# A change to a kernel

A Trainium2 kernel in raw Bass. Each change is traced through the code before it is run; then its result is given, and at the end why.

## The inputs

From the reference program:

~~~python
kernel_name = 'mk_flamingo_gated_d4_seqx_r8_2cd954'
~~~

The reference program's inputs, by name, type and shape:

~~~text
x: float32 [32, 64, 256]
ctx_2048: float32 [32, 64, 256]
mask_BxS2_bk0: bool [32, 64]
g_xattn: float32 [4]
g_ffn: float32 [4]
L0_ffn_gate_w: float32 [8, 256]
L0_ffn_w1: float32 [8, 256, 176]
L0_ffn_w3: float32 [8, 256, 176]
L0_ffn_w2: float32 [8, 176, 256]
L0_ffn_sw1: float32 [256, 352]
L0_ffn_sw3: float32 [256, 352]
L0_ffn_sw2: float32 [352, 256]
L1_xattn_Wq: float32 [256, 256]
L1_xattn_Wg: float32 [256, 256]
L1_xattn_bg: float32 [256]
L1_xattn_Wkv: float32 [512, 256]
L1_xattn_Wo: float32 [256, 256]
L1_ffn_router_w: float32 [8, 256]
L1_ffn_gate_w: float32 [8, 512, 256]
L1_ffn_up_w: float32 [8, 512, 256]
L1_ffn_down_w: float32 [8, 256, 512]
L2_xattn_Wq: float32 [256, 256]
L2_xattn_Wk: float32 [64, 256]
L2_xattn_Wv: float32 [64, 256]
L2_xattn_Wfc: float32 [256, 256]
L2_xattn_bfc: float32 [256]
L2_ffn_W1: float32 [7, 256, 256]
L2_ffn_Wg: float32 [7, 256, 256]
L2_ffn_W2: float32 [7, 256, 256]
L2_ffn_Ws1: float32 [256, 256]
L2_ffn_Wsg: float32 [256, 256]
L2_ffn_Ws2: float32 [256, 256]
L2_ffn_gate_w: float32 [256, 7]
L2_ffn_gate_b: float32 [7]
L2_ffn_biases: float32 [7]
L3_xattn_decay: float32 []
L3_xattn_W_in: float32 [256, 256]
L3_xattn_b_in: float32 [256]
L3_xattn_W_out: float32 [256, 256]
L3_xattn_b_out: float32 [256]
L3_xattn_gamma: float32 [256]
L3_xattn_beta: float32 [256]
L3_ffn_w1: float32 [1024, 256]
L3_ffn_w2: float32 [256, 1024]
~~~

## The kernel

This version passes the check below. Parts that the changes do not touch are left out, as marked.

~~~python
from contextlib import ExitStack
import numpy as np
import concourse.bass as bass
from concourse import mybir
ACT = mybir.ActivationFunctionType
ALU = mybir.AluOpType
AX = mybir.AxisListType
F32 = mybir.dt.float32
F32R = mybir.dt.float32r
BF16 = mybir.dt.bfloat16
U8 = mybir.dt.uint8
ds = bass.ds
# ... lines 13 to 35 left out
def build_program(nc, io):
    ctx = ExitStack()
    with ctx:
# ... lines 39 to 51 left out
        xn = sb("xn", [P, BT, D])
# ... lines 53 to 95 left out
        def hold(eng, s, value):
            eng.wait_ge(s, value)
            eng.sem_inc(passed, 1)
# ... lines 99 to 107 left out
        weight.loaded, weight.turned, weight.ready = sems("weight", "loaded turned ready")
        weight_counts = [(0, 0, 0)]
        def count_weights(loaded, turned, ready):
            was = Names()
            was.loaded, was.turned, was.ready = weight_counts[-1]
            weight_counts.append((was.loaded + loaded, was.turned + turned, was.ready + ready))
# ... lines 114 to 188 left out
            def scalar(act, i, at=0):
                for c in range(DC):
                    act.wait_ge(n.tp, (n.first_tp + i) * DC + c + 1)
                    to = flat(xhi[:, c:c + 1, ds(i * BLK, BLK)]) if parts is None else parts[:, c, :]
                    act.activation(to, bank[at + c][:, :], ACT.Copy).then_inc(n.hi, 1)
# ... lines 194 to 202 left out
        def make_scan():
# ... lines 204 to 218 left out
            def scalar(act):
                act.wait_ge(scan.loaded, 16)
                act.activation(decay, decay, ACT.Sigmoid).then_inc(scan.keep, 1)
# ... lines 222 to 247 left out
            scan.vector_steps = (vector_powers, vector_series, vector_weights)
# ... lines 249 to 263 left out
        def layer0_attention(before, done):
# ... lines 265 to 286 left out
            def gpsimd(pool):
# ... lines 288 to 308 left out
                pool.memset(raw[:, :], 0.0).then_inc(gated_sems[2], 1)
# ... lines 310 to 314 left out
            def scalar(act):
                scalar_in(act, 0, 0)
                def step(t, k):
                    j = k % 2
                    if inside(t - 2):
                        act.wait_ge(s.probT_ps, t - 1)
                        act.activation(probT[:, j, :], TURN[j][:, 0:P], ACT.Copy).then_inc(s.probT, 1)
                    if inside(t + 1):
                        scalar_in(act, t + 1, k + 1)
                    if inside(t):
                        act.wait_ge(s.soft, t * SOFT + SOFT)
                        act.activation(prob[:, j, :], score[:, j, :], ACT.Exp, bias=neg_max[:, j:j + 1],
                                       accum_out=total[:, k:k + 1]).then_inc(s.exp, 1)
                over_tiles(act, step)
# ... lines 329 to 388 left out
                def step(t, k):
                    j = k % 2
                    if inside(t + 1):
                        tensor_in(pe, t + 1, (k + 1) % RING)
                    if inside(t):
                        hold(pe, s.inT, t + 1)
                        if not isinstance(t, int) or t >= 2:
                            hold(pe, s.soft, t * SOFT - 2 * SOFT + 1)
                        for c in range(DC):
                            mm = pe.matmul(SCORE[j][:, 0:P], inT[:, j, c, :], inT[:, j, DC + c, :], start=c == 0, stop=c == DC - 1)
                        mm.then_inc(s.score_ps, 1)
                    if inside(t - 1):
                        hold(pe, s.exp, t)
                        pe.transpose(TURN[1 - j][:, 0:P], prob[:, 1 - j, :], ident[:, :]).then_inc(s.probT_ps, 1)
                    if inside(t - 2):
                        hold(pe, s.probT, t - 1)
                        if not inside(t):
                            hold(pe, done, t - 3)
                        pe.matmul(OUT[j][:, 0:D], probT[:, j, :], flat(context[:, ds(t - 2, 1), :]), start=True, stop=True).then_inc(s.out, 1)
# ... lines 408 to 411 left out
        def make_router(name, use, lay, scratch, lead, experts, top, gate, w_rows, dram_w, dram_b=None, dram_bias=None):
# ... lines 413 to 415 left out
            E = experts
# ... lines 417 to 488 left out
            def scalar_last(act):
                act.wait_ge(r.soft, use + 1)
                act.activation(prob, r.logits, ACT.Exp).then_inc(r.exp, 1)
# ... lines 492 to 494 left out
            def vector_lead(dve):
                links.append(linker(dve, r.chain, chain0))
                if lead:
                    links[0](dve.tensor_scalar(flat(r.shares[:, 0:lead, :]), ones[:, 0:lead * TILES], gate, None, ALU.mult))
# ... lines 499 to 535 left out
            r.vector_lead = vector_lead
            r.vector_steps = (vector_soft, vector_prob, vector_compare, vector_ties, vector_rank, vector_shares)
# ... lines 538 to 541 left out
        def make_entry(norm, router, quant=None):
# ... lines 543 to 557 left out
            def scalar(act):
                for i in range(BLOCKS + 2):
                    if i < BLOCKS:
                        norm.scalar(act, i, i % 2 * DC)
                        if quant:
                            quant.scalar(act, i)
                    if i >= 2:
                        router.scalar_keep(act, i - 2)
                    if 1 <= i <= BLOCKS:
                        router.scalar_logits(act, i - 1)
            def tensor(pe):
                for i in range(BLOCKS + 2):
# ... lines 570 to 573 left out
                    if i >= 2:
                        router.tensor_turn(pe, i - 2)
                    if 1 <= i <= BLOCKS:
                        router.tensor_logits(pe, norm, i - 1)
            n.vector, n.gpsimd, n.scalar, n.tensor = vector, gpsimd, scalar, tensor
            return n
        gated_sems = sems("gated", "raw raw_free zeroed whi wlo w_free up1 up2 silu hid ahi alo down shares acc")
        gated_counts = [(0, 0, 0, 0, 0)]
        def gated_experts(name, sublayer, split, turn, gate, before, done, experts, top, router_args, chunks, outputs, groups, load, up_width, down_chunks, more_steps=()):
# ... lines 583 to 586 left out
            router = make_router(name, split, lay, (flat(xn), flat(ctx_sb)), per, experts, top, gate, *router_args)
            norm = make_norm(sublayer, split=split, turn=turn)
            entry = make_entry(norm, router)
            steps = router.vector_steps + more_steps
            shares_now = lay(2 * per, TILES)
            s = Names()
            (
                s.raw, s.raw_free, s.zeroed, s.whi, s.wlo, s.w_free, s.up1, s.up2, s.silu, s.hid, s.ahi, s.alo,
                s.down, s.shares, s.acc
            ) = gated_sems
# ... lines 597 to 604 left out
            was.raw, was.groups, was.units, was.shares, was.accs = gated_counts[-1]
            gated_counts.append((was.raw + groups * 16 * NL, was.groups + groups, was.units + groups * UNITS,
# ... lines 607 to 615 left out
            raw_ready = (s.zeroed, 1) if was.groups == 0 else (weight.turned, weight_counts[-1][1])
            def sync(sp):
                router.sync(sp)
                sp.wait_ge(*raw_ready)
                def group(n):
                    sp.wait_ge(s.raw_free, was.groups + n + 1)
# ... lines 622 to 627 left out
            def gpsimd(pool):
                if was.groups == 0:
                    pool.sem_inc(s.raw_free, 1)
                pool.wait_ge(*before)
                router.gpsimd(pool)
                entry.gpsimd(pool)
                def split_low(n, slot):
# ... lines 635 to 638 left out
                    pool.sem_inc(s.raw_free, 1)
# ... lines 640 to 654 left out
            def scalar_group(act, n, slot, more, routing=False):
                for u in range(UNITS):
# ... lines 657 to 663 left out
                    if u == 1 and routing:
                        router.scalar_last(act)
                    if u == NC and more:
                        split_high(act, n + 1, 1 - slot)
            def scalar(act):
                split_high(act, 0, 0)
                entry.scalar(act)
                scalar_group(act, 0, 0, True, routing=True)
                over_groups(act, lambda n, slot, more: scalar_group(act, n, slot, more))
            def vector_group(dve, n, slot, routing=False):
                dve.wait_ge(s.acc, was.accs + n * ACCS + 2)
                dve.tensor_copy(shares_now[:, slot * per:(slot + 1) * per, :], router.shares[:, ds(n * per, per), :]).then_inc(s.shares, 1)
# ... lines 676 to 711 left out
            def vector(dve):
                dve.wait_ge(*before)
                router.vector_weights(dve)
                router.vector_lead(dve)
                entry.vector(dve)
                if was.groups == 0:
                    dve.sem_inc(s.hid, 2)
                    dve.sem_inc(s.acc, 2)
# ... lines 720 to 722 left out
                dve.sem_inc(done, TILES)
# ... lines 724 to 765 left out
            def tensor(pe):
                pe.wait_ge(*before)
                if was.groups == 0:
                    pe.sem_inc(s.w_free, 2)
                    pe.sem_inc(s.down, 2)
                router.tensor_weights(pe)
                entry.tensor(pe)
                pe.wait_ge(router.kept, router.all_kept)
                def group(n, slot):
                    tensor_group(pe, n, slot)
                    pe.wait_ge(s.down, was.units + (n + 1) * UNITS + 2)
                    pe.sem_inc(s.w_free, 1)
# ... lines 778 to 780 left out
        def layer0_experts(before, done):
# ... lines 782 to 805 left out
            return gated_experts("f0", 1, 0, 0, gates[:, 4:5], before, done, EXPERTS, 2, (True, io["L0_ffn_gate_w"]),
# ... lines 807 to 809 left out
                                 more_steps=scan.vector_steps)
        def layer1_attention(before, done):
# ... lines 812 to 836 left out
            was = count_weights(loaded=16 * 5, turned=4, ready=DC * 4)
# ... lines 838 to 840 left out
            def sync(sp):
# ... lines 842 to 844 left out
                sp.wait_ge(*before)
# ... lines 846 to 868 left out
            def scalar(act):
                for j, (_, w, _, n) in enumerate(weights):
                    act.wait_ge(weight.turned, was.turned + j + 1)
                    for c in range(DC):
                        at = c * n * P
                        act.activation(w[:, c, :], bank[j + at // 512][:, at % 512:at % 512 + n * P], ACT.Copy).then_inc(weight.ready, 1)
                scalar_in(act, 0, 0)
                def step(t, k):
                    j = k % 2
                    if inside(t - 2):
                        act.wait_ge(s.attT_ps, t - 1)
                        act.activation(attendedT[:, j, :], OUT[:, 0:D], ACT.Copy).then_inc(s.attT, 1)
                    if inside(t + 1):
                        scalar_in(act, t + 1, k + 1)
                    if inside(t):
                        act.wait_ge(s.keyq_ps, t + 1)
                        act.activation(neg[:, j, :], KEYQ[:, :], ACT.Relu, scale=-1.0).then_inc(s.neg, 1)
                        act.wait_ge(s.neg, t + 1)
                        act.activation(grown[:, j, :], neg[:, j, :], ACT.Exp, scale=-1.0).then_inc(s.grown, 1)
                        act.wait_ge(s.val_ps, t + 1)
                        act.activation(values[:, j, :, 0:P], VAL[:, 0:D].rearrange("p (c e) -> p c e", c=DC), ACT.Copy).then_inc(s.values, 1)
                        act.activation(gate[:, j, :], VAL[:, D:2 * D], ACT.Tanh, scale=0.5).then_inc(s.gate, 1)
                over_tiles(act, step)
            def vector_norm(dve, t, k):
                norm.vector_tile(dve, t, k, xn[:, k, :])
            def vector(dve):
                dve.wait_ge(*before)
# ... lines 896 to 900 left out
                def step(t, k):
# ... lines 902 to 929 left out
                    if inside(t - 2):
                        hold(dve, done, before[1] + t - 1)
# ... lines 932 to 941 left out
            def tensor(pe):
                pe.wait_ge(*before)
                pe.wait_ge(weight.loaded, was.loaded + 16 * 5)
                for j, (_, _, a0, n) in enumerate(weights):
# ... lines 946 to 949 left out
                    tp.then_inc(weight.turned, 1)
# ... lines 951 to 953 left out
                def step(t, k):
# ... lines 955 to 997 left out
                    if inside(t - 1):
                        hold(pe, s.att, t)
                        if not isinstance(t, int) or t >= 2:
                            hold(pe, done, before[1] + t - 1)
# ... lines 1002 to 1006 left out
        quant_sems = sems("quant", "chain scale shifted tp turned")
        def make_quant(use, lay, scratch, dst):
            n = Names()
            n.chain, n.scale, n.shifted, n.tp, n.turned = quant_sems
# ... lines 1011 to 1029 left out
            def tensor(pe, i):
                pe.wait_ge(n.shifted, (n.first + i) * BT + BT)
                if i:
                    pe.wait_ge(n.turned, (n.first + i) * DC)
                for c in range(DC):
                    for k in range(BT):
                        tp = pe.transpose(bank[6 + c][:, k * P:(k + 1) * P], shifted[:, i % 2, k, c * P:(c + 1) * P], ident[:, :])
                tp.then_inc(n.tp, 1)
            def scalar(act, i):
                act.wait_ge(n.tp, n.first + i + 1)
                for c in range(DC):
                    act.activation(dst[:, c, i * BLK:(i + 1) * BLK], bank[6 + c][:, :], ACT.Copy, bias=-MAGIC).then_inc(n.turned, 1)
            n.vector, n.scalar, n.tensor = vector, scalar, tensor
            return n
        whole_sems = sems("whole", "raw size total chain ternary tern shifted w_tp w up relu once prod peak pair rate turned "
                            "wholeT down acc")
        whole_used = Names()
        def layer1_experts(before, done):
            E, I = 8, 512
            IC = I // P
            AHEAD, PEAK_AHEAD, SHIFT_AHEAD = 6, 5, 1
            RING = 8
            RELUS = 4
            TURN_AT = (4, 7, 10)
            SIZE_AT = (0, 2, 5)
            TOTAL_AT = 8
            SCALES_AT = 9
            MAT = I * D // P
            GATE, UP, DOWN = 0, 1, 2
            lay = Layout()
            prod = lay(RING, I)
            router = make_router("f1", 1, lay, (flat(prod[:, 0:2, :]), flat(prod[:, 2:4, :])), 0, E, 2, gates[:, 5:6], True, io["L1_ffn_router_w"])
            norm = make_norm(3, split=1, turn=1)
            xqT = lay(DC, TOK, dt=BF16)
            quant = make_quant(0, lay, flat(prod[:, RING // 2:, :]), xqT)
            entry = make_entry(norm, router, quant)
            step3 = lay(TILES)
            relu, once = lay(RELUS, I), lay(2, I)
            shifted, wholeT = lay(2, I), lay(2, I, dt=BF16)
            up_w = lay(2, 2, DC, I, dt=BF16)
            down_w = lay(2, IC, D, dt=BF16)
            tern = lay(3, MAT, dt=BF16)
            size_sum, mean, per_mean = lay(3), lay(3), lay(3)
            factor, inv = lay(TILES), lay(TILES)
            least, out_factor = lay(2, TILES), lay(2, TILES)
            peak, unit, rate, out_scale = lay(TILES), lay(TILES), lay(TILES), lay(TILES)
            s = Names()
            (
                s.raw, s.size, s.total, s.chain, s.ternary, s.tern, s.shifted, s.w_tp, s.w, s.up, s.relu, s.once,
                s.prod, s.peak, s.pair, s.rate, s.turned, s.wholeT, s.down, s.acc
            ) = whole_sems
            raw_m = [[raw[:, m * MAT:(m + 1) * MAT] for m in range(3)], [flat(v[:, :, :]) for v in (xn, ctx_sb, ctx_in)]]
            unused = flat(whi[:, :, :])[:, 0:3 * MAT].rearrange("p (m k) -> p m k", m=3)
            turn = bank[4][:, :]
            w_turn = bank[5][:, :].bitcast(BF16)
            totals = bank[5][:, 0:3]
            CHAIN = 7
            units = E * TILES
            after = whole_used
            after.tern_signal = s.tern
            after.raw, after.size, after.total, after.chain, after.tern = E * 48, E * 3, E, 2 + E * CHAIN, E * 3 + 3
# ... lines 1091 to 1100 stand in the diff
                        src = io[w][ds(n, 1)].rearrange("o (a p) k -> p (o a) k", p=P)
                        sp.dma_start(raw_m[slot][m].rearrange("p (a k) -> p a k", k=width), src).then_inc(s.raw, 16)
                load(0, 0)
                sp.wait_ge(s.size, 3)
                load(1, 1)
                with sp.Fori(1, E // 2) as i:
                    for slot in range(2):
                        n = 2 * i + slot
                        sp.wait_ge(s.size, n * 3)
                        sp.wait_ge(s.tern, n * 3)
                        load(n, slot)
            def scalar_size(act, n, slot, m):
                act.wait_ge(s.raw, n * 48 + 48)
                if not isinstance(n, int) or n:
                    act.wait_ge(s.size, n * 3 + m)
                act.activation(unused[:, m, :], raw_m[slot][m], ACT.Abs, accum_out=size_sum[:, m:m + 1]).then_inc(s.size, 1)
            def tensor_total(pe, n):
                hold(pe, s.size, n * 3 + 3)
                if not isinstance(n, int) or n:
                    hold(pe, s.w, n * 3)
                pe.matmul(totals, ones[:, :], size_sum, start=True, stop=True).then_inc(s.total, 1)
            def vector_scale(dve, n, slot, op):
                if op == 0:
                    dve.wait_ge(s.total, n + 1)
                dve.wait_ge(s.chain, n * CHAIN + 2 + op)
                of_gate, of_up, of_down = (mean[:, m:m + 1] for m in (GATE, UP, DOWN))
                if op == 0:
                    ins = dve.tensor_scalar(mean, totals, 1.0 / (I * D), QUANT_EPS, ALU.mult, ALU.max)
                elif op == 1:
                    ins = dve.reciprocal(per_mean, mean)
                elif op == 2:
                    ins = dve.tensor_scalar(factor, step3, of_gate, of_gate, ALU.mult, ALU.mult)
                elif op == 3:
                    ins = dve.tensor_scalar(factor, factor, of_up, None, ALU.mult)
                elif op == 4:
                    ins = dve.reciprocal(inv, factor)
                elif op == 5:
                    ins = dve.tensor_scalar(least[:, slot, :], inv, QUANT_EPS / 127, None, ALU.mult)
                else:
                    share = router.shares[:, n, :] if isinstance(n, int) else flat(router.shares[:, ds(n, 1), :])
                    ins = dve.scalar_tensor_tensor(out_factor[:, slot, :], factor, of_down, share, ALU.mult, ALU.mult)
                ins.then_inc(s.chain, 1)
            def ternary(eng, n, slot, m, part):
                w = raw_m[slot][m]
                if part == 0:
                    hold(eng, s.chain, n * CHAIN + 4)
                    eng.tensor_scalar(w, w, per_mean[:, m:m + 1], MAGIC, ALU.mult, ALU.add).then_inc(s.ternary, 1)
                elif part == 1:
                    hold(eng, s.ternary, (n * 3 + m) * 2 + 1)
                    eng.tensor_scalar(tern[:, m, :], w, MAGIC, -1.0, ALU.subtract, ALU.max).then_inc(s.ternary, 1)
                else:
                    hold(eng, s.ternary, (n * 3 + m) * 2 + 2)
                    eng.tensor_scalar(tern[:, m, :], tern[:, m, :], 1.0, None, ALU.min).then_inc(s.tern, 1)
            def tensor_turn(pe, n, m):
                hold(pe, s.tern, n * 3 + m + 4)
                hold(pe, s.w, n * 3 + m + 1)
                rows, cols = (DC, IC) if m == DOWN else (IC, DC)
                for c in range(cols):
                    for a in range(rows):
                        at = (c * rows + a) * P
                        tp = pe.transpose(w_turn[:, at:at + P], tern[:, m, (a * cols + c) * P:(a * cols + c + 1) * P], identb[:, :])
                tp.then_inc(s.w_tp, 1)
            def scalar_weights(act, n, slot, m):
                act.wait_ge(s.w_tp, n * 3 + m + 1)
                to = down_w[:, slot, :, :] if m == DOWN else up_w[:, slot, m, :, :]
                act.activation(flat(to), w_turn, ACT.Copy).then_inc(s.w, 1)
            def scalar_relu(act, n, t):
# ... lines 1168 to 1170 left out
            def scalar_shift(act, n, t):
                U = n * TILES + t
                act.wait_ge(s.rate, n * (TILES // 2) + t // 2 + 1)
                act.wait_ge(s.turned, U + 1)
                act.activation(shifted[:, t % 2, :], prod[:, t % RING, :], ACT.Copy, scale=rate[:, t:t + 1],
                               bias=MAGIC).then_inc(s.shifted, 1)
            def scalar_back(act, n, t):
                act.wait_ge(s.turned, n * TILES + t + 3)
# ... lines 1179 to 1191 left out
                dve.tensor_reduce(peak[:, t:t + 1], prod[:, t % RING, :], AX.X, ALU.max, apply_absolute_value=True).then_inc(s.peak, 1)
            def vector_unit(dve, n, t, slot):
                two = slice(t - 1, t + 1)
                dve.wait_ge(s.peak, n * TILES + t + 1)
                dve.scalar_tensor_tensor(unit[:, two], peak[:, two], 1.0 / 127, least[:, slot, two], ALU.mult, ALU.max).then_inc(s.pair, 1)
            def vector_rate(dve, n, t, slot):
                two = slice(t - 1, t + 1)
                hold(dve, s.pair, (n * (TILES // 2) + t // 2) * 2 + 1)
                dve.reciprocal(rate[:, two], unit[:, two]).then_inc(s.rate, 1)
                dve.tensor_tensor(out_scale[:, two], unit[:, two], out_factor[:, slot, two], ALU.mult).then_inc(s.pair, 1)
            def vector_back(dve, n, t):
                U = n * TILES + t
                dve.wait_ge(s.down, U + 1)
                dve.wait_ge(s.pair, (n * (TILES // 2) + t // 2) * 2 + 2)
                dve.scalar_tensor_tensor(X[:, t, :], bank[6 + t % 2][:, 0:D], out_scale[:, t:t + 1], X[:, t, :],
                                         ALU.mult, ALU.add).then_inc(s.acc, 1)
                if isinstance(n, int) and n == E - 1:
                    dve.wait_ge(s.acc, U + 3)
                    next_stat(dve, t)
            def tensor_up(pe, n, t, slot):
                hold(pe, s.once, n * TILES + t + 1)
                for m in (GATE, UP):
                    for c in range(DC):
                        mm = pe.matmul(bank[2 * m + t % 2][:, :], xqT[:, c, t * P:(t + 1) * P], up_w[:, slot, m, c, :],
                                       start=c == 0, stop=c == DC - 1)
                mm.then_inc(s.up, 1)
            def tensor_turn_tile(pe, n, t):
                hold(pe, s.shifted, n * TILES + t + RING + 1)
                for c in range(IC):
                    tp = pe.transpose(turn[:, c * P:(c + 1) * P], shifted[:, t % 2, c * P:(c + 1) * P], ident[:, :])
                tp.then_inc(s.turned, 1)
            def tensor_down(pe, n, t, slot):
                hold(pe, s.wholeT, n * TILES + t + 1)
                hold(pe, s.acc, n * TILES + t + 1)
                for c in range(IC):
                    mm = pe.matmul(bank[6 + t % 2][:, 0:D], wholeT[:, t % 2, c * P:(c + 1) * P], down_w[:, slot, c, :],
                                   start=c == 0, stop=c == IC - 1)
                mm.then_inc(s.down, 1)
            def over_experts(eng, step):
                with eng.Fori(0, even // 2) as i:
                    for slot in range(2):
                        step(2 * i + slot, slot, True)
                for n in range(even, E):
                    step(n, n % 2, n + 1 < E)
            def another(n):
                return not isinstance(n, int) or n + 2 < E
            def following(n, t, slot, lead):
                return (n, t + lead, slot) if t + lead < TILES else (n + 1, t + lead - TILES, 1 - slot)
            def gpsimd(pool):
                pool.wait_ge(*before)
                router.gpsimd(pool)
                entry.gpsimd(pool)
                pool.sem_inc(s.prod, RELUS)
                for t in range(AHEAD):
                    gpsimd_prod(pool, 0, t)
                def step(n, slot, more):
                    for t in range(TILES):
                        if t + AHEAD < TILES or more:
                            gpsimd_prod(pool, *following(n, t, slot, AHEAD)[0:2])
                        if t < 9 and t % 3 == 0 and more:
# ... lines 1252 to 1264 stand in the diff
                for t in range(AHEAD):
                    scalar_relu(act, 0, t)
                for t in range(SHIFT_AHEAD):
                    scalar_shift(act, 0, t)
                def step(n, slot, more):
                    for t in range(TILES):
                        if t in SIZE_AT and another(n):
                            scalar_size(act, n + 2, slot, SIZE_AT.index(t))
                        if t + SHIFT_AHEAD < TILES or more:
                            scalar_shift(act, *following(n, t, slot, SHIFT_AHEAD)[0:2])
                        if t - 1 in TURN_AT and more:
                            scalar_weights(act, n + 1, 1 - slot, TURN_AT.index(t - 1))
                        scalar_back(act, n, t)
                        if t + AHEAD < TILES or more:
                            scalar_relu(act, *following(n, t, slot, AHEAD)[0:2])
                over_experts(act, step)
            def vector(dve):
                dve.wait_ge(*before)
# ... lines 1283 to 1309 stand in the diff
                        vector_rate(dve, 0, t, 0)
                def step(n, slot, more):
                    for t in range(TILES):
                        if t + AHEAD < TILES or more:
                            vector_once(dve, *following(n, t, slot, AHEAD)[0:2])
                        if (t + PEAK_AHEAD - 1) % 2 and (t + PEAK_AHEAD - 1 < TILES or more):
                            vector_rate(dve, *following(n, t, slot, PEAK_AHEAD - 1))
                        if t + PEAK_AHEAD < TILES or more:
                            vector_peak(dve, *following(n, t, slot, PEAK_AHEAD)[0:2])
                        vector_back(dve, n, t)
                        if (t + PEAK_AHEAD) % 2 and (t + PEAK_AHEAD < TILES or more):
                            vector_unit(dve, *following(n, t, slot, PEAK_AHEAD))
                        if t < 9 and t % 3 and more:
                            ternary(dve, n + 1, 1 - slot, *divmod(t, 3))
                        if t >= SCALES_AT and another(n):
                            vector_scale(dve, n + 2, slot, t - SCALES_AT)
                over_experts(dve, step)
                dve.wait_ge(s.acc, E * TILES + 2)
                dve.sem_inc(done, TILES)
            def tensor(pe):
                pe.wait_ge(*before)
                router.tensor_weights(pe)
                entry.tensor(pe)
                pe.wait_ge(quant.turned, DC * BLOCKS)
                pe.wait_ge(router.kept, router.all_kept)
                tensor_total(pe, 0)
# ... lines 1336 to 1344 stand in the diff
                        if t == TOTAL_AT and another(n):
                            tensor_total(pe, n + 2)
                        tensor_turn_tile(pe, n, t)
                        if t + AHEAD < TILES or more:
                            if t + AHEAD == TILES:
                                hold(pe, s.w, (n + 1) * 3 + 3)
                            tensor_up(pe, *following(n, t, slot, AHEAD))
                        if t == 0:
                            hold(pe, s.w, n * 3 + 4)
                        tensor_down(pe, n, t, slot)
                        if t in TURN_AT and more:
                            if TOTAL_AT < t and another(n):
                                hold(pe, s.chain, (n + 2) * CHAIN + 3)
                            tensor_turn(pe, n + 1, TURN_AT.index(t))
                over_experts(pe, step)
            return sync, gpsimd, scalar, vector, tensor
        def layer2_attention(before, done):
            HEADS, GROUPS, HD = 32, 8, 8
            GD = GROUPS * HD
            PAIRS = HEADS // GROUPS // 2
            UNITS = BATCH * PAIRS
            QB = 4
            PARTS = BATCH // QB
            PT = QB * SEQ // P
            SLOTS = 2 * QB
            ROUND = SLOTS * PAIRS
            SC = GROUPS * SEQ // P
            AUG = HD + 1
            lay = Layout()
            wqT, wkT, wvT, wfT = lay(DC, 2, P), lay(DC, P), lay(DC, GD), lay(2, D)
            xT, cT = lay(DC, QB * SEQ), lay(DC, QB, 2, SEQ)
            qT = lay(SLOTS, 2 * SEQ)
            kT = lay(QB, SEQ)
            kblk = lay(QB, GROUPS, SEQ)
            vblk = lay(SLOTS, SC, 2 * AUG)
            score, prob, probT = lay(2, GROUPS * SEQ), lay(2, GROUPS * SEQ), lay(2, GROUPS * SEQ)
            top, inv = lay(2, GROUPS), lay(2, PAIRS, GROUPS)
            attended, attendedT = lay(2, PAIRS, GD), lay(2, 2, SEQ)
            band, in_group = lay(2, GROUPS), lay(GROUPS)
            bias = lay(D)
            norm = make_norm(4)
            s = Names()
            (
                s.fold, s.group, s.ones, s.bias, s.biased, s.ctx_ps, s.cT, s.x_ps, s.xT, s.kv_ps, s.kT,
                s.vblk, s.q_ps, s.qT, s.kblk, s.score, s.top, s.shifted, s.exp, s.probT_ps, s.probT, s.read, s.inv, s.att, s.attT_ps,
                s.attT, s.out
            ) = sems("a2", "fold group ones bias biased ctx_ps cT x_ps xT kv_ps kT vblk q_ps qT kblk score top "
                     "shifted exp probT_ps probT read inv att attT_ps attT out")
            was = count_weights(loaded=16 * 5, turned=1, ready=2 * DC + 4)
            raw_q, raw_f = raw[:, 0:2 * D].rearrange("p (a k) -> p a k", a=2), raw[:, 2 * D:4 * D].rearrange("p (a k) -> p a k", a=2)
            raw_k, raw_v = raw[:, 4 * D:5 * D], raw[:, 5 * D:6 * D]
            fold_f = raw[:, 6 * D:8 * D].rearrange("p (a m k) -> p a m k", a=DC, m=2)
            raw_b = raw[:, 8 * D:9 * D]
            SOFT, IN, TURN, READ, OUT = (bank[0], bank[1]), bank[2], (bank[3], bank[4]), (bank[5], bank[6]), bank[7]
            def inside(i, x, units):
                return not isinstance(i, int) or 0 <= x < units
            def over_units(eng, step, last):
                for x in range(ROUND // 2):
                    step(0, x)
                with eng.Fori(0, UNITS // ROUND - 1) as i:
# ... lines 1405 to 1412 left out
            def sync(sp):
                sp.wait_ge(whole_used.tern_signal, whole_used.tern)
# ... lines 1415 to 1426 left out
            def gpsimd(pool):
                pool.wait_ge(*before)
# ... lines 1429 to 1478 left out
            def scalar(act):
# ... lines 1480 to 1484 left out
                act.wait_ge(weight.turned, was.turned + 1)
# ... lines 1486 to 1496 left out
                def step(i, x):
                    if inside(i, x, UNITS):
                        act.wait_ge(s.shifted, i * ROUND + x + 1)
                        act.activation(prob[:, x % 2, :], score[:, x % 2, :], ACT.Exp, scale=HD ** -0.5).then_inc(s.exp, 1)
                    if inside(i, x - 1, UNITS):
                        act.wait_ge(s.probT_ps, i * ROUND + x)
                        act.activation(probT[:, (x - 1) % 2, :], TURN[(x - 1) % 2][:, :], ACT.Copy).then_inc(s.probT, 1)
                    if x % 4 == 3 and inside(i, x - 7, UNITS):
                        act.wait_ge(s.attT_ps, nth(i, x - 7, TILE_U) + 1)
                        act.activation(attendedT, OUT[:, 0:2 * P].rearrange("p (b m t) -> p m b t", b=2, m=2), ACT.Copy).then_inc(s.attT, 1)
                    if 1 <= x % PART <= 4 and inside(i, x + PART, UNITS):
                        scalar_stages[x % PART - 1](act, nth(i, x, PART) + 1, (x // PART + 1) % 2)
# ... lines 1509 to 1511 left out
            def vector(dve):
                dve.wait_ge(*before)
# ... lines 1514 to 1523 left out
                def step(i, x):
# ... lines 1525 to 1546 left out
                    if x % 4 == 1 and inside(i, x - 9, UNITS):
# ... lines 1548 to 1551 left out
                        hold(dve, done, before[1] + t + 1)
# ... lines 1553 to 1598 left out
            def tensor(pe):
                pe.wait_ge(*before)
# ... lines 1601 to 1611 left out
                tp.then_inc(weight.turned, 1)
# ... lines 1613 to 1617 left out
                def step(i, x):
# ... lines 1619 to 1637 left out
                    if x % 2 == 1 and inside(i, x - 5, UNITS):
# ... lines 1639 to 1641 left out
                        if j == 0 and (not isinstance(B, int) or B):
                            hold(pe, done, before[1] + nth(i, x - 5, TILE_U))
# ... lines 1644 to 1655 left out
        def layer2_experts(before, done):
# ... lines 1657 to 1662 left out
            return gated_experts("f2", 5, 2, 2, gates[:, 6:7], before, done, EXPERTS, 3,
# ... lines 1664 to 1666 left out
        def make_whole_weights():
# ... lines 1668 to 1670 left out
            MAT = I * D // P
# ... lines 1672 to 1675 left out
            tern = lay(2, MAT, dt=BF16)
# ... lines 1677 to 1679 left out
            (
                whole.raw, whole.size, whole.total, whole.chain, _, whole.tern, _, whole.w_tp, whole.w
# ... lines 1682 to 1684 left out
            w.CHAIN = 7
            def sync(sp):
                sp.wait_ge(gated_sems[1], gated_counts[-1][1] + 1)
# ... lines 1688 to 1690 left out
            def scalar_sizes(act):
                act.wait_ge(whole.raw, was.raw + 32)
                for m in range(2):
                    act.activation(tern[:, m, :], raw_m[:, m, :], ACT.Abs, accum_out=size_sum[:, m:m + 1]).then_inc(whole.size, 1)
            def tensor_total(pe):
                pe.wait_ge(whole.size, was.size + 2)
                pe.matmul(bank[5][:, 0:2], ones[:, :], size_sum, start=True, stop=True).then_inc(whole.total, 1)
            def vector(dve):
# ... lines 1699 to 1703 left out
                for m in range(2):
                    v = raw_m[:, m, :]
                    link(dve.tensor_scalar(v, v, per_mean[:, m:m + 1], MAGIC, ALU.mult, ALU.add))
                    link(dve.tensor_scalar(tern[:, m, :], v, MAGIC, -1.0, ALU.subtract, ALU.max))
                    dve.tensor_scalar(tern[:, m, :], tern[:, m, :], 1.0, None, ALU.min).then_inc(whole.tern, 1)
            def tensor_turn(pe):
                for q in range(4):
                    m, half = divmod(q, 2)
                    pe.wait_ge(whole.tern, was.tern + m + 1)
                    for j in range(IC):
                        at = j * D + half * P if m == UP else (j % 2) * I + (half * IC // 2 + j // 2) * P
                        tp = pe.transpose(bank[q][:, :].bitcast(BF16)[:, j * P:(j + 1) * P], tern[:, m, at:at + P], identb[:, :])
# ... lines 1716 to 1725 left out
        def layer3_attention(before, done):
# ... lines 1727 to 1751 left out
            was = count_weights(loaded=16 * 6, turned=1, ready=2)
# ... lines 1753 to 1765 left out
            def gpsimd(pool):
                pool.wait_ge(*before)
# ... lines 1768 to 1785 left out
            def scalar(act):
                whole.scalar_sizes(act)
                act.wait_ge(weight.turned, was.turned + 1)
                act.activation(flat(w_in), bank[0][:, :], ACT.Copy).then_inc(weight.ready, 1)
                act.activation(flat(w_out), bank[1][:, :], ACT.Copy).then_inc(weight.ready, 1)
                act.wait_ge(s.pooled_ps, BLOCKS)
                act.activation(pooled_rows, bank[2][0:BATCH, 0:D], ACT.Copy).then_inc(s.pooled, 1)
                act.wait_ge(s.pooled_ps, BLOCKS + 1)
                act.activation(flat(pooled), bank[2][:, D:D + DC * BATCH], ACT.Copy).then_inc(s.pooled, 1)
                act.wait_ge(s.affine, 3)
                def norm_block(i):
                    for t in range(i * BT, (i + 1) * BT):
                        act.activation(y[:, t, :], X[:, t, :], ACT.Identity, scale=ln_rstd[:, t:t + 1], bias=shift[:, t:t + 1]).then_inc(s.normed, 1)
                norm_block(0)
                act.wait_ge(s.state_ps, 1)
                act.activation(flat(state), bank[3][:, 0:DC * BATCH], ACT.Copy).then_inc(s.state, 1)
                act.wait_ge(s.summary_ps, 1)
                act.activation(summary, bank[4][0:BATCH, 0:D], ACT.Copy).then_inc(s.summary, 1)
                for i in range(1, BLOCKS):
                    norm_block(i)
                whole.scalar_keep(act)
            def vector(dve):
                dve.wait_ge(*before)
# ... lines 1809 to 1829 left out
                def outputs(i):
# ... lines 1831 to 1840 left out
                    for k in range(BT):
                        dve.wait_ge(done, before[1] + i * BT + k + 1)
# ... lines 1843 to 1848 left out
            def tensor(pe):
                pe.wait_ge(*before)
# ... lines 1851 to 1856 left out
                tp.then_inc(weight.turned, 1)
# ... lines 1858 to 1893 left out
        def layer3_experts(before, done):
# ... lines 1895 to 1909 left out
            (
                s.raw, s.size, s.total, s.chain, s.ternary, s.tern, s.shifted, s.w_tp, s.w, s.up, s.relu, s.once,
                s.prod, s.peak, s.pair, s.rate, s.turned, s.wholeT, s.down, s.acc
# ... lines 1913 to 1929 left out
            def scalar_back(act, T, k):
                act.wait_ge(s.turned, was.turned + T + 1)
# ... lines 1932 to 1949 left out
            def tensor_up(pe, T, k):
                hold(pe, s.relu, was.relu + T * 2 - 2)
                for h in range(2):
                    for c in range(DC):
                        mm = pe.matmul(bank[2 * (k % 2) + h][:, :], flat(xqT[:, c:c + 1, ds(T * P, P)]), up_w[:, c, h * HALF:(h + 1) * HALF],
                                       start=c == 0, stop=c == DC - 1)
                mm.then_inc(s.up, 1)
            def tensor_turn(pe, T, k):
# ... lines 1958 to 1960 left out
                tp.then_inc(s.turned, 1)
# ... lines 1962 to 1972 left out
            def scalar(act):
                for i in range(BLOCKS):
                    quant.scalar(act, i)
                for T in range(2):
                    scalar_gelu(act, T, T)
                def step(i, more):
                    for k in range(BT):
                        T = i * BT + k
                        scalar_back(act, T, k)
                        if k + 2 < BT or more:
                            scalar_gelu(act, T + 2, k)
                over_blocks(act, step)
            def vector(dve):
                dve.wait_ge(*before)
# ... lines 1987 to 1992 left out
                dve.wait_ge(s.chain, was.chain + weights.CHAIN + 1)
                vector_front(dve, 0, 0)
                def step(i, more):
                    for k in range(BT):
                        T = i * BT + k
                        if k + 1 < BT or more:
                            vector_front(dve, T + 1, k + 1)
                        vector_back(dve, T, k)
                over_blocks(dve, step)
                dve.wait_ge(s.acc, was.acc + TILES)
                dve.sem_inc(done, TILES)
            def tensor(pe):
                for i in range(BLOCKS):
                    quant.tensor(pe, i)
                pe.wait_ge(quant.turned, (quant.first + BLOCKS) * DC)
                pe.wait_ge(s.w, was.w + 4)
                pe.wait_ge(s.chain, was.chain + weights.CHAIN + 1)
                for T in range(2):
                    tensor_up(pe, T, T)
                def step(i, more):
                    for k in range(BT):
                        T = i * BT + k
                        tensor_turn(pe, T, k)
                        if k + 2 < BT or more:
                            tensor_up(pe, T + 2, k)
                        tensor_down(pe, T, k)
# ... lines 2019 to 2062 left out
def kernel(**inputs):
# ... lines 2064 to 2067 left out
    for name in INPUTS:
# ... lines 2069 to 2072 left out
        io[name] = nc.dram_tensor("in_" + name, a.shape, mybir.dt.from_np(a.dtype), kind="ExternalInput").ap()
    io["out"] = nc.dram_tensor("out", (BATCH, SEQ, D), F32, kind="ExternalOutput").ap()
    build_program(nc, io)
    return run_bass_kernel_spmd(nc, [arrays], core_ids=[0]).results[0]["out"]
~~~

## The check

Each version is built for the chip and then run in the instruction-level simulator with its race detector on. The run must end, and the outputs must be finite and agree with the reference within bounds. A version can fail by a data race, a semaphore race, a deadlock, NaN or inf, wrong values, a read of memory that it has not written, or a refusal by the build. The simulator fills memory that was never written with NaN and refuses most reads of bytes that still belong to an earlier tile.

## Change 1, to the kernel above

~~~diff
--- before.py
+++ after.py
@@ -1091,10 +1091,11 @@
             after.w_tp, after.w = E * 3, E * 3 + 1
             after.up = after.relu = after.peak = after.pair = after.wholeT = after.down = units
             after.rate, after.shifted, after.turned, after.acc = units // 2, units + RING, units + 2, units + 2
+            raw_free = gated_counts[-1][1] + 1
             even = E - 2
             def sync(sp):
-                sp.wait_ge(*before)
                 router.sync(sp)
+                sp.wait_ge(gated_sems[1], raw_free)
                 def load(n, slot):
                     for m, w in ((GATE, "L1_ffn_gate_w"), (UP, "L1_ffn_up_w"), (DOWN, "L1_ffn_down_w")):
                         width = I if m == DOWN else D
@@ -1252,13 +1253,14 @@
                             ternary(pool, n + 1, 1 - slot, *divmod(t, 3))
                 over_experts(pool, step)
             def scalar(act):
-                entry.scalar(act)
-                router.scalar_last(act)
+                act.wait_ge(*before)
                 act.sem_inc(s.w, 1)
                 for m in range(3):
                     scalar_size(act, 0, 0, m)
+                entry.scalar(act)
                 for m in range(3):
                     scalar_weights(act, 0, 0, m)
+                router.scalar_last(act)
                 for m in range(3):
                     scalar_size(act, 1, 1, m)
                 act.sem_inc(s.shifted, RING)
@@ -1283,27 +1285,29 @@
                 dve.sem_inc(s.tern, 3)
                 router.vector_weights(dve)
                 entry.vector(dve)
-                router.vector_lead(dve)
-                for step in router.vector_steps:
-                    step(dve)
                 dve.wait_ge(quant.chain, 2 * BLOCKS)
                 dve.tensor_tensor(step3, quant.step, quant.step, ALU.mult).then_inc(s.chain, 1)
                 dve.wait_ge(s.chain, 1)
                 dve.tensor_tensor(step3, step3, quant.step, ALU.mult).then_inc(s.chain, 1)
                 dve.wait_ge(s.chain, 2)
-                for op in range(CHAIN):
+                for op in range(2):
                     vector_scale(dve, 0, 0, op)
                 for m in range(3):
                     for part in range(3):
                         ternary(dve, 0, 0, m, part)
-                for op in range(CHAIN):
-                    vector_scale(dve, 1, 1, op)
+                router.vector_lead(dve)
+                for step in router.vector_steps:
+                    step(dve)
+                for op in range(2, CHAIN):
+                    vector_scale(dve, 0, 0, op)
                 dve.sem_inc(s.once, 2)
                 dve.sem_inc(s.acc, 2)
                 for t in range(AHEAD):
                     vector_once(dve, 0, t)
                     if t >= AHEAD - PEAK_AHEAD:
                         vector_peak(dve, 0, t - (AHEAD - PEAK_AHEAD))
+                for op in range(CHAIN):
+                    vector_scale(dve, 1, 1, op)
                 for t in range(1, PEAK_AHEAD, 2):
                     vector_unit(dve, 0, t, 0)
                     if t < PEAK_AHEAD - 1:
@@ -1336,9 +1340,11 @@
                 for m in range(3):
                     tensor_turn(pe, 0, m)
                 pe.wait_ge(s.w, 4)
+                pe.sem_inc(s.turned, 2)
+                for t in range(2):
+                    tensor_up(pe, 0, t, 0)
                 tensor_total(pe, 1)
-                pe.sem_inc(s.turned, 2)
-                for t in range(AHEAD):
+                for t in range(2, AHEAD):
                     tensor_up(pe, 0, t, 0)
                 def step(n, slot, more):
                     for t in range(TILES):
~~~

### Trace

1. The hunks in order.
- Hunk 1, sync: the `before` wait goes; `router.sync(sp)` runs first, then a wait on `gated_sems[1]` (raw_free) for `gated_counts[-1][1] + 1`. It gates `load(0, 0)` into `raw`.
- Hunk 2, scalar: a `before` wait is added. `sem_inc(s.w, 1)` and three `scalar_size(0)` move ahead of `entry.scalar`; `router.scalar_last` moves behind `scalar_weights(0)`. Touches `unused`, `size_sum`, `s.size`.
- Hunk 3, vector: scale ops 0..1 and `ternary(0)` move before the router steps, ops 2..6 after them, and expert 1's scales after the once/peak lead.
- Hunk 4, tensor: `s.turned` +2 and `tensor_up` for t = 0, 1 move ahead of `tensor_total(1)`. Banks 0 to 3.

2. Does the new vector order starve a wait? `s.chain` reaches 2 from the two `step3` products. Op 0 of expert 0 waits 2, op 1 waits 3, giving 4. `ternary` part 0 holds `0 * CHAIN + 4`, met. Op 2 waits 4, and op 6 waits 8 and leaves 9. Expert 1 op 0 waits 7 + 2 = 9. The counts fit, and each op is present once.

3. Does the crossed order of ACT, PE and DVE form a cycle? PE `tensor_total(0)` holds `s.size` 3, given by ACT before the entry. `tensor_turn(0, 0)` holds `s.tern` 4, which is the initial 3 plus one, and `s.w` 1. ACT copies weights at `s.w_tp` 1, 2, 3, so `s.w` becomes 4. None of this needs `router.scalar_last`. Then DVE runs the router steps and ACT answers with `r.exp`. PE `tensor_up` t = 0, 1 needs `s.once` 1 and 2, met by `sem_inc(s.once, 2)`. `tensor_total(1)` holds `s.size` 6, from ACT after `scalar_last`. DVE reaches `vector_once(0, 0)` before it needs `s.total` 2. From t = 2 PE needs once 3, which that call gives. No cycle shows.

4. Reuse of `size_sum`, `totals` and `mean`. ACT writes `size_sum` for expert 1 after its wait on `s.w_tp` 3; those transposes follow `tensor_total(0)` on PE, where matmuls complete in order. PE rewrites `totals` after `s.w` 4, which rests on `s.tern`, hence on op 0 having read the bank. Expert 1's `mean` is written after expert 0's op 6 through `s.chain` 9. These close.

5. Who may still read `raw` when `load(0, 0)` writes it? `raw_m[0]` is `raw[:, 0:3072]`, with D = 256 and MAT = 1024. The new wait only says that layer 0's expert groups have released it. Layer 1 attention comes between, with `count_weights(loaded=16 * 5, turned=4, ...)` and PE transposes after `weight.loaded`. `gated_experts` uses `weight.turned` for this purpose after an attention layer. The source of those transposes is in lines left out, so this is a strong suspicion only: if it is `raw`, the removed `before` wait was the one that ordered it.

6. What does the earlier `s.size` release? Sync has `load(0, 0)`, `sp.wait_ge(s.size, 3)`, `load(1, 1)`. `raw_m[1]` is `(xn, ctx_sb, ctx_in)`, so m = 0 of expert 1 is a DMA into all of `xn`. In the old order the three `scalar_size(0)` stood behind `entry.scalar` and `router.scalar_last`, so `s.size` 3 implied that the entry's blocks were normalised, turned and copied. Now ACT reaches 3 after `before` and the raw load, with `entry.scalar` not begun.

7. Does the entry use `xn`? `make_norm(3, split=1, turn=1)` receives no `lay` and no buffer, so its normalised rows must sit in a shared one. `xn` is `[P, BT, D]`, one block of tiles, and attention passes `xn[:, k, :]` to `norm.vector_tile`. The entry's writer lies in lines left out, but `xn` is the buffer that fits. DVE or Pool would then write it and PE transpose it, while the DMA of `load(1, 1)` writes it too.

8. Could another wait keep that DMA away? Sync has only `router.sync`, raw_free and `s.size` 3 before it. The new `act.wait_ge(*before)` orders it behind attention, not behind entry blocks 0 to BLOCKS - 1. The Trainium skill's DMA page says a DMA's ordering comes from semaphores, with any wait done by the issuing sequencer before dispatch; none here names the norm or the router. `tensor_total(0)` stands behind `router.kept`, but sync does not wait for `s.total`.

9. Remaining places. PE's early `tensor_up` writes banks 0 to 3 after `router.kept` and `quant.turned`, so entry's PSUM copies are finished. `scalar_relu` still follows `scalar_last`, which needs `r.soft`.

10. Weighing: the semaphore counts fit and no hang shows. The unordered DMA of expert 1's gate weights into `xn` during the entry is met first by the race detector, with the `raw` overwrite in step 5 a second candidate. Stale or mixed values would come behind it. The forecast is a data race.

Verdict before the run: it fails with a data race (chance of passing: 12 in 100).

### Result

The version failed with a data race.

~~~text
RaceCondition: Single-core race (core 0)
WRITE(xn) without proper synchronization with prior op WRITE(xn) that updates whole_raw to 64, but this WRITE only waited on whole_raw >= 0. The prior op is SDMA packets on HWDGE queue of SP (qSPDynamicHW) engines 0,1,2,3,4,5,6,7,8,9,10,11,12,13,14,15 (#98 on engine 0).
Prior Instruction I-223 :  SP DMACopy wait:S[whole_size]>=3 out=[dt.float32@xn_set:[[1024, 128], [256, 4], [1, 256]]] in=[dt.float32@in_L1_ffn_gate_w_set+131072:[[256, 128], [32768, 4], [1, 256]]] queue=qSPDynamicHW mode=Copy oob_is_err=True cce_op=AluOpType.bypass single_packet=False ant_dge_precooked=True  update:S[whole_raw]+=16
Current Instruction I-4892 : DVE TensorScalarPtr wait:S[norm_rstd]>=52 out=[dt.float32@xn_set:[[1024, 128], [1, 256]]] in=[dt.float32@resid_set:[[4096, 128], [1, 256]], dt.float32@ln_mv_set:[[32, 128], [1, 1]], dt.float32@ln_rstd_set:[[16, 128], [1, 1]]] op0=AluOpType.subtract reverse0=False op1=AluOpType.mult reverse1=False apply_transpose=False is_tensor_scalar_addr=False is_scalar_tensor_tensor=False is_tensor_tensor_scan=False negate_second_output=False  update:S[norm_xn]++1
~~~

## Trying a fix

Step 6 found this fault. I-223 is `load(1, 1)` of the gate weights into `xn`, released by `whole_size` 3; I-4892 is DVE's normalising write. `sync` needs the entry's end: `quant.turned` at `DC * BLOCKS`, which follows every `norm.scalar` and quantising copy on ACT.

~~~diff
--- before.py
+++ after.py
@@ -1104,4 +1104,5 @@
                 load(0, 0)
                 sp.wait_ge(s.size, 3)
+                sp.wait_ge(quant.turned, DC * BLOCKS)
                 load(1, 1)
                 with sp.Fori(1, E // 2) as i:
~~~

The last quantising copy follows ACT's waits for every block's transposes, so `xn` should be free. No cycle arises: `load(0, 0)` and expert 0's sizes precede the entry, and expert 1's sizes follow it. PE already waits for the same count. The remaining risk is an entry reader of `xn` in left-out lines, or a hidden conflict over `raw`; the run reached the entry without reporting the latter. Chance of passing: 83 in 100.

The patched version passed the check.

The pass confirms that the added wait closes the race on `xn`; the patched version was not run on a chip. "the entry's end" is too late a name: `entry.scalar` still issues `router.scalar_keep` and `router.scalar_logits` after the last `quant.scalar`. That nothing later reads `xn` rests on left-out lines. The patch cures the fault, giving up only the overlap of `load(1, 1)` with the blocks up to that copy.

## Why change 1 failed

The deciding rule is in the message and the code: two writes to the same bytes need an order, and a semaphore count proves only what its producer stood behind. Before the change, the three `scalar_size(act, 0, 0, m)` followed `entry.scalar(act)` and `router.scalar_last(act)`, which protected `xn`.

A chip could give wrong values: engines run independently and, by the Trainium skill's DMA page, a DMA is held for a semaphore only by a wait on its issuing sequencer, so normalised rows or weights can be overwritten. That was not run.

The trace in hindsight. The forecast was right. Steps 6 to 8 decided it, and they hold: `s.size` 3 lost its meaning when ACT's sizes moved ahead of the entry, and no other printed wait orders `load(1, 1)` behind the entry.

Step 7 inferred the `xn` writer from left-out lines; the message settles it as DVE. Step 5 also rested on left-out lines, and step 3 took the increment of `vector_once` unseen. The patched version keeps step 5's raw_free wait unchanged, and the simulator raised nothing there, so the `raw` overwrite was no fault the checker sees; the source of those transposes stays unprinted.

To carry over. When a change moves a producer of a semaphore earlier on its engine, list every wait on that count and check what else the old position proved, above all for a DMA that reuses a buffer shared with an earlier phase.
